# A change to a kernel

A Trainium2 kernel in Tile. Each change is traced through the code before it is run; then its result is given, and at the end why.

## The inputs

From the reference program:

~~~python
kernel_name = 'mk_macaron_d1_jaxref_r4_484ca6'
~~~

The reference program's inputs, by name, type and shape:

~~~text
L0_attn_x: float32 [32, 512, 256]
L0_attn_Wq: float32 [256, 256]
L0_attn_Wk: float32 [256, 256]
L0_attn_Wv: float32 [256, 256]
L0_attn_Wf: float32 [256, 256]
L0_attn_g_norm_w: float32 [64]
L0_attn_Wo: float32 [256, 256]
L0_ffn_m1: float32 [256, 64]
L0_ffn_m2: float32 [64, 16, 64]
L0_ffn_mb: float32 [16, 64]
L0_ffn_w1: float32 [256, 16, 64]
L0_ffn_w2: float32 [64, 16, 256]
L0_ffn_b2: float32 [256]
~~~

## The kernel

This version passes the check below. Parts that the changes do not touch are left out, as marked.

~~~python
from contextlib import ExitStack
import concourse.bass as bass
import concourse.tile as tile
from concourse import mybir
from concourse._compat import with_exitstack
F32 = mybir.dt.float32
F32R = mybir.dt.float32r
BF16 = mybir.dt.bfloat16
I32 = mybir.dt.int32
AF = mybir.ActivationFunctionType
ALU = mybir.AluOpType
AX = mybir.AxisListType
PSUM = bass.MemoryType.PSUM
P = 128
LN_EPS = 1e-5
NORM_EPS = 1e-5
ROUND = 1.5 * 2.0**14
ROUND2 = 1.5 * 2.0**24
BIG = 2.0**120
F_MAX = 2.0**36
E_MAX = 2.0**98
NLV = 7
SF = 0
SE = NLV + 1
NSLOT = NLV + 2
def _tables():
# ... lines 27 to 57 left out
    }
def _late(ap, lv):
    names = "abc"[: len(ap.shape) - 1]
    outer = " ".join(names)
    h = 1 if lv == 0 else 1 << (lv - 1)
    v = ap.rearrange(f"{outer} (n u h) -> {outer} n u h", u=2, h=h)
    idx = tuple([slice(None)] * (len(names) + 1) + [0 if lv == 0 else 1])
    return v[idx]
class _Engine:
    def __init__(self, plan, name, real):
        self.plan, self.name, self.real = plan, name, real
    def __getattr__(self, method):
        def record(*args, **kw):
            self.plan.record(self.name, method, getattr(self.real, method), args, kw)
        return record
class Plan:
    ACROSS = {"tensor": 197.0, "vector": 150.0, "scalar": 170.0, "gpsimd": 130.0, "sync": 2000.0}
    WITHIN = {"tensor": 0.0, "vector": 127.0, "scalar": 143.0, "gpsimd": 130.0, "sync": 2000.0}
    DMA_BYTES = 180.0
    def __init__(self, nc):
        self.ops = []
        self.preds = []
        self.rank = []
        self.touched = {}
        self.users = {}
        self.heads = {}
        self.slots = {}
        self.at = None
        for name in ("tensor", "vector", "scalar", "gpsimd", "sync"):
            setattr(self, name, _Engine(self, name, getattr(nc, name)))
    @staticmethod
    def free_range(ap):
        dims = list(ap.ap)
        row = dims[0][0]
        first = ap.offset % row if row else ap.offset
        return first, first + sum(abs(s) * (n - 1) for s, n in dims[1:])
    @staticmethod
    def width(ap):
        n = 1
        for k in list(ap.shape)[1:]:
            n *= k
        return n
    def cost(self, engine, method, out, ins, kw, accum):
        if engine == "sync":
            sb = [a for a in [out, *ins] if a.space == bass.MemoryType.SB][0]
            size = 2 if sb.dtype == BF16 else 4
            return max(650.0, self.width(sb) * list(sb.shape)[0] * size / self.DMA_BYTES)
        if method in ("memset", "preload_act_table_set"):
            return 200.0
        n = max(self.width(a) for a in [out, *ins] if a is not None)
        in_psum = any(a.space == PSUM for a in [out, *ins])
        ptrs = sum(self.width(a) == 1 for a in ins) + accum
        if engine == "tensor":
            k = self.width(out)
            if method == "transpose":
                return 110.0
            if out.dtype == F32 and ins[0].dtype == F32:
                if list(out.shape)[0] > 64:
                    return max(212.0, k * 4 / 2.4 + 5)
                return k * 4 / 4.8 + 38
            return max(100.0 if ins[0].dtype == F32R else 56.0, k / 2.4 + 2.5)
        if engine == "vector":
            if method in ("tensor_copy", "tensor_scalar", "tensor_scalar_mul") and not in_psum:
                return n / 1.92 + 50 + 50 * ptrs
            return n / 0.96 + 68
        if engine == "scalar":
            return n / 1.2 + (51 if in_psum else 93) + 93 * ptrs
        if method == "tensor_scalar":
            return n * 0.85 + 100
        return n * 2.1 + 90
    def record(self, engine, method, call, args, kw):
# ... lines 129 to 143 left out
        for ap, writes in [(a, False) for a in ins] + [(a, True) for a in outs]:
            if ap.space not in (PSUM, bass.MemoryType.SB):
                continue
            t = ap.tensor.name
            lo, hi = (0, 1 << 30) if ap.space == PSUM else self.free_range(ap)
            if t not in self.touched:
                self.touched[t] = []
                self.users[t] = set()
# ... lines 152 to 175 left out
        for (_, bufs), tiles in self.slots.items():
# ... lines 177 to 231 left out
    def issue(self, tc):
        with tc.manual_schedule():
            for i in self.order():
                _, call, args, kw, _ = self.ops[i]
                call(*args, **kw)
# ... lines 237 to 260 left out
):
    nc = plan = Plan(tc.nc)
    NB, T, DM = x.shape
    H, DK = 4, 64
    NP = H // 2
    NCH = T // P
    KC = DM // P
    D1, D2 = mb.shape
    FF = D1 * D2
    NFC = FF // P
    DL = m1.shape[1]
    TU = 2 * P
    NU = T // TU
    G = 512 // D2
    def bc(ap, axis, n):
        a = ap.unsqueeze(axis)
        shape = list(a.shape)
        shape[axis] = n
        return a.to_broadcast(shape)
    cp = ctx.enter_context(tc.tile_pool(name="const", bufs=1))
    fast = ctx.enter_context(ExitStack())
    def pool(stack, name, bufs=1, psum=False):
        if psum:
            return stack.enter_context(tc.tile_pool(name=name, bufs=bufs, space=PSUM))
        return stack.enter_context(tc.tile_pool(name=name, bufs=bufs))
    fp, sp, kp = (pool(fast, n) for n in ("ffn", "seq", "chunk"))
    ps_m, ps_f, ps_a, ps_s = (
        pool(fast, n, k, True) for n, k in (("ps_m", 2), ("ps_f", 3), ("ps_a", 2), ("ps_s", 1))
    )
    xs = {}
    def load_x(b):
        t = sp.tile([P, NCH, DM], F32, tag="x", name=f"x_{b}", bufs=4)
        nc.sync.dma_start(out=t, in_=x[b].rearrange("(c p) d -> p c d", p=P))
        xs[b] = t
    def split(name, shape, src_load, tag, pool, bufs=1):
        st = pool.tile(shape, F32, tag=tag, name=f"st_{name}", bufs=bufs)
        src_load(st)
        hl = cp.tile([shape[0], 2] + shape[1:], F32R, tag=name, name=f"{name}_hl")
        nc.scalar.copy(hl[:, 0], st)
        nc.vector.tensor_sub(hl[:, 1], st, hl[:, 0])
        return hl
    ident = cp.tile([P, P], F32, tag="ident", name="ident")
    nc.sync.dma_start(out=ident, in_=ident_d)
    load_x(0)
    m1_hl = split(
        "m1", [P, KC, 2, DL],
        lambda st: [
            nc.sync.dma_start(out=st[:, :, u, :], in_=m1.rearrange("(kc p) l -> p kc l", p=P))
            for u in range(2)
        ], "xT", fp, 3,
    )
    m2_st = fp.tile([P, FF], F32, tag="hT", name="m2_st", bufs=2)
    for u in range(2):
        nc.sync.dma_start(out=m2_st[u * DL : (u + 1) * DL], in_=m2.rearrange("l a b -> l (a b)"))
    m2_a = cp.tile([P, FF], F32R, tag="m2a", name="m2_a")
    nc.scalar.copy(m2_a, m2_st)
    m2_b = cp.tile([DL + 2, FF], F32R, tag="m2b", name="m2_b")
    nc.vector.tensor_sub(m2_b[0:DL], m2_st[0:DL], m2_a[0:DL])
    mb_st = fp.tile([DL + 2, FF], F32, tag="hT", name="mb_st", bufs=2)
    mb_hi = fp.tile([DL + 2, FF], F32R, tag="eqT", name="mb_hi", bufs=3)
# ... lines 321 to 324 left out
    rows = slice(DL, DL + 2)
    nc.scalar.copy(mb_hi[rows], mb_st[rows])
    sel = cp.tile([DL + 2, 1], F32, tag="sel", name="sel")
# ... lines 328 to 331 left out
    sgn = cp.tile([DL + 2, 1], F32, tag="sgn", name="sgn")
    nc.vector.tensor_scalar(sgn[rows], sel[rows], 2.0, -1.0, ALU.mult, ALU.add)
    nc.vector.tensor_scalar(m2_b[rows], m2_b[rows], sgn[rows], None, ALU.mult)
    pick_f = kp.tile([P, P], F32, tag="aw", name="pick_f", bufs=5)
    nc.sync.dma_start(out=pick_f, in_=pick_d)
    pick = cp.tile([P, P], BF16, tag="pick", name="pick")
    nc.vector.tensor_copy(pick, pick_f)
    w1_hl = split(
        "w1", [P, KC, FF],
        lambda st: nc.sync.dma_start(out=st, in_=w1.rearrange("(kc p) a b -> p kc (a b)", p=P)),
        "hT", fp, 2,
    )
    w2_v = w2.rearrange("b (c u) m -> u b c m", u=2)
    w2_hl = split(
        "w2", [P, NFC, DM],
        lambda st: [
            nc.sync.dma_start(out=st[u * D2 : (u + 1) * D2], in_=w2_v[u]) for u in range(2)
        ], "hT", fp, 2,
    )
    hb2 = cp.tile([P, DM], F32, tag="hb2", name="hb2")
    nc.sync.dma_start(out=hb2, in_=b2.unsqueeze(0).to_broadcast([P, DM]))
    nc.vector.tensor_scalar_mul(hb2, hb2, 0.5)
    def proj(w):
        return lambda st: nc.sync.dma_start(out=st, in_=w.rearrange("(kc p) e -> p kc e", p=P))
    wq_hl = split("wq", [P, KC, DM], proj(wq), "qT", sp)
    wk_hl = split("wk", [P, KC, DM], proj(wk), "kT", sp)
    def load_vf(st):
        nc.sync.dma_start(out=st[:, :, 0:DM], in_=wv.rearrange("(kc p) e -> p kc e", p=P))
        nc.sync.dma_start(out=st[:, :, DM:], in_=wf.rearrange("(kc p) e -> p kc e", p=P))
    wvf_hl = split("wvf", [P, KC, 2 * DM], load_vf, "v", sp)
    gw = cp.tile([P, 1], F32, tag="gw", name="gw")
    for u in range(2):
        nc.sync.dma_start(out=gw[u * DK : (u + 1) * DK], in_=g_norm_w.unsqueeze(1))
    def load_wo(st):
        nc.sync.dma_start(out=st, in_=wo.rearrange("(kc p) e -> p kc e", p=P))
        nc.vector.tensor_scalar(st, st, gw, None, ALU.mult)
    wo_hl = split("wo", [P, KC, DM], load_wo, "ktok", sp)
    cum_st = sp.tile([P, 4, P], F32, tag="L", name="cum_st")
    nc.sync.dma_start(out=cum_st, in_=cum_d)
    cum = cp.tile([P, 4, P], F32R, tag="cum", name="cum")
    nc.scalar.copy(cum, cum_st)
    causal = cp.tile([P, P], F32, tag="causal", name="causal")
    nc.sync.dma_start(out=causal, in_=causal_d)
    one = cp.tile([P, 1], F32, tag="one", name="one")
    nc.gpsimd.memset(one, 1.0)
    eighth = cp.tile([P, 2], F32, tag="eighth", name="eighth")
# ... lines 378 to 380 left out
    run = cp.tile([P, 8], F32, tag="run", name="run")
    nc.gpsimd.memset(run, 0.0)
    eqs, lr2s = [], []
    for n in range(2):
        t = cp.tile([P, D1, D2], BF16, tag=f"eq{n}", name=f"eq{n}")
        nc.gpsimd.memset(t.rearrange("p g d -> p (g d)"), 1.0)
        eqs.append(t)
        t = cp.tile([DL + 2, TU], F32R, tag=f"lr2{n}", name=f"lr2{n}")
        nc.gpsimd.memset(t.bitcast(F32), 1.0)
        lr2s.append(t)
    st = ps_s.tile([P, 2, NP, 2, DK], F32, tag="st", name="st")
    nc.vector.memset(st.rearrange("p i a u m -> p (i a u m)"), 0.0)
    def inv_sqrt(pool, var, n, scale, eps, name):
        v = pool.tile([P, n], F32, tag="rs_v", name=f"rsv_{name}", bufs=2)
        nc.vector.tensor_scalar(v, var, scale, eps, ALU.mult, ALU.add)
        return newton(pool, v, n, name)
    def newton(pool, v, n, name):
        y = pool.tile([P, n], F32, tag="rs_y", name=f"rsy_{name}", bufs=2)
        a = pool.tile([P, n], F32, tag="rs_a", name=f"rsa_{name}", bufs=2)
        nc.scalar.activation(y, v, AF.Ln)
        nc.scalar.activation(y, y, AF.Exp, scale=-0.5)
        nc.vector.tensor_mul(a, y, y)
        nc.vector.scalar_tensor_tensor(a, a, -0.5, v, ALU.mult, ALU.mult)
        nc.vector.scalar_tensor_tensor(y, a, 1.5, y, ALU.add, ALU.mult)
        return y
    def norm(xt, pool, name):
        st = pool.tile([P, NCH, 6], F32, tag="ln_st", name=f"st_{name}", bufs=2)
        mv = pool.tile([P, NCH, 2], F32, tag="ln_mv", name=f"mv_{name}", bufs=2)
        for c in range(NCH):
            nc.vector.bn_stats(st[:, c, :], xt[:, c, :])
            nc.vector.bn_aggr(mv[:, c, :], st[:, c, :])
        rstd = inv_sqrt(pool, mv[:, :, 1], NCH, 1.0, LN_EPS, name)
        nmr = pool.tile([P, NCH], F32, tag="ln_nmr", name=f"nmr_{name}", bufs=2)
        nc.vector.scalar_tensor_tensor(nmr, mv[:, :, 0], -1.0, rstd, ALU.mult, ALU.mult)
        return nmr, rstd
    def norm_transposed(xt, nmr, rstd, c0, hi, lo, psum, tag, name):
        pt = psum.tile([P, KC, 2, P], F32, tag=tag, name=f"pxT_{name}")
        for n in range(2):
            c = c0 + n
            xn = kp.tile([P, DM], F32, tag="xn", name=f"xn_{name}_{c}", bufs=2)
            nc.scalar.activation(
                xn, xt[:, c, :], AF.Identity, bias=nmr[:, c : c + 1], scale=rstd[:, c : c + 1]
            )
            for kc in range(KC):
                nc.tensor.transpose(pt[:, kc, n, :], xn[:, kc * P : (kc + 1) * P], ident)
        ptv = pt.rearrange("p k n t -> p k (n t)")
        nc.scalar.copy(hi, ptv)
        nc.vector.tensor_sub(lo, ptv, hi)
    def mm3(o, ws, xs_, first=True, last=True, **kw):
        n = len(ws)
        for i in range(n):
            (wh, wl), (xh, xl) = ws[i], xs_[i]
            for j, (a, b_) in enumerate(((wh, xh), (wh, xl), (wl, xh))):
                nc.tensor.matmul(
                    o, a, b_, start=(first and i == 0 and j == 0),
                    stop=(last and i == n - 1 and j == 2), **kw,
                )
    n_eq, n_lr = [0], [0]
    def ffn_a(unit):
        xt, name, u, lnorm = unit["x"], unit["name"], unit["u"], unit["norm"]
# ... lines 441 to 443 left out
        nmr, rstd = lnorm[0]
        c0 = u * 2
        nm = f"{name}_{u}"
        xT = fp.tile([P, 2, KC, TU], F32R, tag="xT", name=f"xT_{nm}", bufs=3)
        unit["xT"] = xT
        norm_transposed(xt, nmr, rstd, c0, xT[:, 0], xT[:, 1], ps_m, "ps", nm)
        nc.gpsimd.tensor_add(xt[:, c0 : c0 + 2, :], xt[:, c0 : c0 + 2, :], bc(hb2, 1, 2))
        yield 440
        pl = ps_m.tile([P, TU], F32, tag="ps", name=f"pl_{nm}")
# ... lines 453 to 457 left out
        lr = fp.tile([P, TU], F32R, tag="lr", name=f"lr_{nm}", bufs=2)
# ... lines 459 to 464 left out
        eqT = fp.tile([P, NFC, TU], BF16, tag="eqT", name=f"eqT_{nm}", bufs=3)
        unit["eqT"] = eqT
        for n in range(2):
            eq = eqs[n_eq[0] % 2]
            n_eq[0] += 1
            for hf in range(FF // 512):
                pm = ps_m.tile([P, G, D2], F32, tag="ps", name=f"pm_{nm}_{n}_{hf}")
# ... lines 472 to 476 left out
                mx = fp.tile([P, G], F32, tag="mx", name=f"mx_{nm}_{n}_{hf}", bufs=2)
# ... lines 478 to 486 left out
    def ffn_w1(unit):
        xT, eqT = unit["xT"], unit["eqT"]
        nm = f"{unit['name']}_{unit['u']}"
        hT = fp.tile([P, 2, NFC, TU], F32R, tag="hT", name=f"hT_{nm}", bufs=2)
        unit["hT"] = hT
        for f2 in range(0, NFC, 2):
            pd = ps_f.tile([P, 2, TU], F32, tag="ps", name=f"pd_{nm}_{f2}")
            for i in range(2):
                fc = f2 + i
                fcols = slice(fc * P, (fc + 1) * P)
                nc.tensor.matmul(pd[:, i, :], pick, eqT[:, fc, :], start=True, stop=False)
                mm3(
                    pd[:, i, :],
                    [(w1_hl[:, 0, kc, fcols], w1_hl[:, 1, kc, fcols]) for kc in range(KC)],
                    [(xT[:, 0, kc], xT[:, 1, kc]) for kc in range(KC)], first=False,
                )
            hi, lo = hT[:, 0, f2 : f2 + 2, :], hT[:, 1, f2 : f2 + 2, :]
            nc.scalar.activation(hi, pd, AF.Relu)
            nc.vector.scalar_tensor_tensor(lo, pd, 0.0, hi, ALU.max, ALU.subtract)
            yield 1530
    def ffn_w2(unit):
        xt, hT, c0 = unit["x"], unit["hT"], unit["u"] * 2
        nm = f"{unit['name']}_{unit['u']}"
        po = ps_f.tile([P, 2, DM], F32, tag="ps", name=f"po_{nm}")
        for n in range(2):
            tok = slice(n * P, (n + 1) * P)
            mm3(
                po[:, n, :], [(hT[:, 0, fc, tok], hT[:, 1, fc, tok]) for fc in range(NFC)],
                [(w2_hl[:, 0, fc], w2_hl[:, 1, fc]) for fc in range(NFC)],
            )
            yield 2620
        nc.vector.scalar_tensor_tensor(
            xt[:, c0 : c0 + 2, :], po, 0.5, xt[:, c0 : c0 + 2, :], ALU.mult, ALU.add
        )
        if unit["last"]:
            b = unit["b"]
            nc.sync.dma_start(
                out=out[b].rearrange("(c p) d -> p c d", p=P)[:, c0 : c0 + 2, :],
                in_=xt[:, c0 : c0 + 2, :],
            )
    def project_out(xt, o, rs, name):
        o_v = o.rearrange("p c (h e) -> p (c h) e", e=DK)
        oT = sp.tile([P, 2, KC, T], F32R, tag="X", name=f"oT_{name}")
        for u in range(NU):
            hs = slice(u * 2 * H, (u + 1) * 2 * H)
            nc.vector.tensor_tensor(o_v[:, hs], o_v[:, hs], bc(rs[:, hs], 2, DK), ALU.mult)
            pt = ps_a.tile([P, KC, 2, P], F32, tag="ps", name=f"poT_{name}_{u}")
            for n in range(2):
                for kc in range(KC):
                    nc.tensor.transpose(
                        pt[:, kc, n, :], o[:, 2 * u + n, kc * P : (kc + 1) * P], ident
                    )
            ptv = pt.rearrange("p k n t -> p k (n t)")
            tok = slice(u * TU, (u + 1) * TU)
            nc.scalar.copy(oT[:, 0, :, tok], ptv)
            nc.vector.tensor_sub(oT[:, 1, :, tok], ptv, oT[:, 0, :, tok])
            yield 440
        for u in range(NU):
            py = ps_a.tile([P, 2, DM], F32, tag="ps", name=f"py_{name}_{u}")
            for n in range(2):
                tok = slice((2 * u + n) * P, (2 * u + n + 1) * P)
                mm3(
                    py[:, n, :], [(oT[:, 0, kc, tok], oT[:, 1, kc, tok]) for kc in range(KC)],
                    [(wo_hl[:, 0, kc], wo_hl[:, 1, kc]) for kc in range(KC)],
                )
            nc.vector.tensor_add(
                xt[:, 2 * u : 2 * u + 2, :], py, xt[:, 2 * u : 2 * u + 2, :]
            )
            yield 1310
    def attention(b):
        xt = xs[b]
        nmr, rstd = norm(xt, sp, f"a{b}")
        yield 0
        X = sp.tile([P, 2, KC, T], F32R, tag="X", name=f"X_{b}")
        for u in range(NU):
            tok = slice(u * TU, (u + 1) * TU)
            norm_transposed(
                xt, nmr, rstd, 2 * u, X[:, 0, :, tok], X[:, 1, :, tok], ps_a, "ps", f"a{b}_{u}"
            )
            yield 440
        kT = sp.tile([P, NP, T], F32, tag="kT", name=f"kT_{b}")
        qT = sp.tile([P, NP, T], F32, tag="qT", name=f"qT_{b}")
        v = sp.tile([P, NCH, DM], F32, tag="v", name=f"v_{b}")
        L = sp.tile([P, NCH, DM], F32, tag="L", name=f"L_{b}")
        sums = sp.tile([P, 8], F32, tag="sums", name=f"sums_{b}", bufs=2)
        n_sum = NCH
        def project(w_hl, is_q, pr):
            cols = slice(pr * P, (pr + 1) * P)
            pp = ps_a.tile([P, T], F32, tag="ps", name=f"pqk_{b}_{pr}_{is_q}")
# ... lines 576 to 579 left out
            sg = sp.tile([P, T], F32, tag="sg", name=f"sg_{b}_{pr}_{is_q}", bufs=1)
# ... lines 581 to 587 left out
            else:
                nc.vector.tensor_mul(kT[:, pr, :], pp, sg)
        for c in range(NCH):
            pvf = ps_a.tile([P, 2 * DM], F32, tag="ps", name=f"pvf_{b}_{c}")
# ... lines 592 to 601 left out
        for pr in range(NP):
            project(wk_hl, False, pr)
            yield 1300
        for pr in range(NP):
# ... lines 606 to 608 left out
        Lhl = sp.tile([P, 2, NCH, DM], F32R, tag="X", name=f"Lhl_{b}")
# ... lines 610 to 617 left out
        ktok = sp.tile([P, NCH, DM], F32, tag="ktok", name=f"ktok_{b}")
        for c2 in range(0, NCH, 2):
            pk = ps_a.tile([P, 2, DM], F32, tag="ps", name=f"pk_{b}_{c2}")
            for c in range(2):
                for pr in range(NP):
                    nc.tensor.transpose(
                        pk[:, c, pr * P : (pr + 1) * P],
                        kT[:, pr, (c2 + c) * P : (c2 + c + 1) * P], ident,
                    )
            nc.scalar.copy(ktok[:, c2 : c2 + 2, :], pk)
            yield 440
        ep = sp.tile([P, NCH, DM], F32, tag="ep", name=f"ep_{b}")
        sd = sp.tile([P, NCH, DM], F32, tag="sd", name=f"sd_{b}")
        inner, outer = slice(1, 3), slice(0, 4, 3)
        for blocks, terms in (
            (inner, ([(1, 1)], [(0, 2)])), (outer, ([(1, 0), (3, 1)], [(0, 3), (2, 2)]))
        ):
            pc = ps_a.tile([P, 2, DM], F32, tag="ps", name=f"pc_{b}_{len(terms[0])}")
# ... lines 636 to 643 left out
            hl = sp.tile([P, 2, 2, DM], F32, tag="t1", name=f"hl_{b}_{len(terms[0])}")
# ... lines 645 to 647 left out
            for d, sign in ((e, -0.125), (g, 0.125)):
                t = sp.tile([P, 2, DM], F32, tag="sg", name=f"el_{b}_{len(terms[0])}_{sign}")
# ... lines 650 to 659 left out
        o = sp.tile([P, NCH, DM], F32, tag="t1", name=f"o_{b}")
        lsum = sp.tile([P, NCH, H], F32, tag="lsum", name=f"lsum_{b}", bufs=2)
        sts = [None]
        for c in range(NCH - 1):
# ... lines 664 to 672 left out
            t = kp.tile([P, 2, NP, P], F32, tag="sts", name=f"sts_{b}_{c}", bufs=2)
# ... lines 674 to 676 left out
        def block(c):
            tok = slice(c * P, (c + 1) * P)
            nm = f"{b}_{c}"
            def by_pairs(po_, a_, m_, q_, i_):
                for pr in range(NP):
                    if c > 0:
                        nc.tensor.matmul(
                            po_[:, pr * P : (pr + 1) * P], q_[:, pr], sts[c][:, i_, pr, :],
                            start=True, stop=False,
                        )
                    for u in range(2):
                        hc = slice((2 * pr + u) * DK, (2 * pr + u + 1) * DK)
                        for i in range(2):
                            nc.tensor.matmul(
                                po_[i * 64 : (i + 1) * 64, hc],
                                a_[u][:, pr, i * 64 : (i + 1) * 64], m_[:, c, hc],
                                start=(c == 0), stop=(c == 0 or u == 1),
                            )
            def token_pairs(k_, q_, name):
                res = []
                for u in range(2):
                    r = slice(u * DK, (u + 1) * DK)
                    pp = ps_a.tile([P, NP, P], F32, tag="ps", name=f"p{name}_{nm}_{u}")
                    for pr in range(NP):
                        nc.tensor.matmul(
                            pp[:, pr, :], k_[r, pr], q_[r, pr], start=True, stop=True
                        )
                    m = kp.tile([P, NP, P], F32, tag="aw", name=f"{name}_{nm}_{u}", bufs=5)
                    nc.vector.tensor_tensor(m, pp, bc(causal, 1, NP), ALU.mult)
                    res.append(m)
                return res
            a = token_pairs(kT[:, :, tok], qT[:, :, tok], "a")
            psd = ps_a.tile([P, NP, P], F32, tag="ps", name=f"psd_{nm}")
            for pr in range(NP):
                nc.tensor.transpose(psd[:, pr, :], sd[:, c, pr * P : (pr + 1) * P], ident)
            sdT = kp.tile([P, NP, P], F32, tag="sdT", name=f"sdT_{nm}", bufs=2)
            nc.scalar.copy(sdT, psd)
            yield 1090
            px = ps_a.tile([P, DM], F32, tag="ps", name=f"px_{nm}")
            by_pairs(px, a, sd, qT[:, :, tok], 0)
            p = kp.tile([P, H, DK], F32, tag="p", name=f"p_{nm}", bufs=2)
            pf = p.rearrange("p h m -> p (h m)")
            nc.vector.tensor_mul(pf, px, ep[:, c, :])
            nmx = kp.tile([P, H], F32, tag="nmx", name=f"nmx_{nm}", bufs=2)
# ... lines 721 to 728 left out
            ppT = ps_a.tile([P, NP, P], F32, tag="ps", name=f"ppT_{nm}")
            for pr in range(NP):
                nc.tensor.transpose(ppT[:, pr, :], pf[:, pr * P : (pr + 1) * P], ident)
            pT = kp.tile([P, NP, P], F32, tag="pT", name=f"pT_{nm}", bufs=2)
            nc.scalar.copy(pT, ppT)
            yield 220
            w = token_pairs(sdT, pT, "w")
            yield 870
            po = ps_a.tile([P, DM], F32, tag="ps", name=f"poa_{nm}")
# ... lines 738 to 753 left out
        sq = sp.tile([P, NCH, DM], F32, tag="ep", name=f"sq_{b}")
        nc.gpsimd.tensor_mul(sq, o, o)
        ss = sp.tile([P, NCH * H], F32, tag="ss", name=f"ss_{b}", bufs=2)
# ... lines 757 to 760 left out
        l2 = sp.tile([P, NCH * H], F32, tag="l2", name=f"l2_{b}", bufs=2)
# ... lines 762 to 766 left out
    def attention_any(xt):
        nmr, rstd = norm(xt, sp, "any")
        X = sp.tile([P, 2, KC, T], F32R, tag="X", name="X")
        for u in range(NU):
            tok = slice(u * TU, (u + 1) * TU)
            norm_transposed(
                xt, nmr, rstd, 2 * u, X[:, 0, :, tok], X[:, 1, :, tok], ps_a, "ps", f"any{u}"
            )
        kT = sp.tile([P, NP, T], F32, tag="kT", name="kT")
        for pr in range(NP):
            cols = slice(pr * P, (pr + 1) * P)
            for w_hl in (wq_hl, wk_hl):
                pp = ps_a.tile([P, 512], F32, tag="ps", name="pqk")
# ... lines 780 to 783 left out
                sg = sp.tile([P, T], F32, tag="sg", name="sg")
# ... lines 785 to 797 left out
        v = sp.tile([P, NCH, DM], F32, tag="v", name="v")
        g8 = sp.tile([P, NCH, DM], F32, tag="g8", name="g8")
        s = sp.tile([P, NCH, DM], F32, tag="s", name="s")
        for c in range(NCH):
            pvf = ps_a.tile([P, 512], F32, tag="ps", name="pvf")
# ... lines 803 to 815 left out
        sT = sp.tile([P, NP, T], F32, tag="sT", name=f"sT", bufs=1)
        k = sp.tile([P, NCH, DM], F32, tag="k", name=f"k", bufs=1)
        for pr in range(NP):
            pt = ps_a.tile([P, 512], F32, tag="ps", name=f"psT_{pr}")
# ... lines 820 to 824 left out
        for c2 in range(0, NCH - 1, 2):
            pk = ps_a.tile([P, 2, DM], F32, tag="ps", name=f"pk_{c2}")
# ... lines 827 to 833 left out
        o = sp.tile([P, NCH, DM], F32, tag="o", name=f"o", bufs=1)
        hk = hv = None
        for c in range(NCH):
# ... lines 837 to 839 left out
            d = kp.tile([P, NSLOT * DM + P], F32, tag="d", name=f"d_{nm}", bufs=1)
            for s0 in range(0, NSLOT, 2):
                pd = ps_a.tile([P, 512], F32, tag="ps", name=f"pdl_{nm}_{s0}")
# ... lines 843 to 862 left out
            dT = kp.tile([P, NP, NLV + 1, P], F32, tag="dT", name=f"dT_{nm}", bufs=1)
            for pr in range(NP):
                for hf in range(2):
                    pd = ps_a.tile([P, 512], F32, tag="ps", name=f"pdT_{nm}_{pr}_{hf}")
# ... lines 867 to 875 left out
            sd = kp.tile([P, NLV + 1, DM], F32, tag="sd", name=f"sd_{nm}", bufs=1)
            nc.gpsimd.tensor_mul(sd, dd[:, 0 : NLV + 1, :], bc(s[:, c, :], 1, NLV + 1))
            sdT = kp.tile([P, NP, NLV, P], F32, tag="sdT", name=f"sdT_{nm}", bufs=1)
            nc.gpsimd.tensor_mul(sdT, dT[:, :, 0:NLV, :], bc(sT[:, :, tok], 2, NLV))
            pa = ps_a.tile([P, H, P], F32, tag="ps", name=f"pa_{nm}")
# ... lines 881 to 885 left out
            for l0 in range(0, NLV + 1, 2):
                a = kp.tile([P, 2, H, P], F32, tag="a", name=f"a_{nm}_{l0}", bufs=2)
# ... lines 888 to 890 left out
                px = ps_a.tile([P, 2, DM], F32, tag="ps", name=f"px_{nm}_{l0}")
# ... lines 892 to 920 left out
            p = kp.tile([P, H, DK], F32, tag="p", name=f"p_{nm}", bufs=2)
            pf = p.rearrange("p h m -> p (h m)")
            nc.gpsimd.tensor_add(pf, dd[:, 1, :], dd[:, 2, :])
            mx = kp.tile([P, H], F32, tag="amx", name=f"amx_{nm}", bufs=2)
# ... lines 925 to 927 left out
            sm = kp.tile([P, H], F32, tag="asm", name=f"asm_{nm}", bufs=2)
# ... lines 929 to 931 left out
            ppT = ps_a.tile([P, NP, P], F32, tag="ps", name=f"ppT_{nm}")
            for pr in range(NP):
                nc.tensor.transpose(ppT[:, pr, :], pf[:, pr * P : (pr + 1) * P], ident)
            pT = kp.tile([P, NP, P], F32, tag="pT", name=f"pT_{nm}", bufs=1)
            nc.scalar.copy(pT, ppT)
            end = kp.tile([P, NP], F32, tag="end", name=f"end_{nm}", bufs=2)
# ... lines 938 to 940 left out
            for l0 in range(0, NLV + 1, 4):
                pw = ps_r.tile([P, H, 4, P // 2], F32, tag="pw", name=f"pw_{nm}_{l0}")
# ... lines 943 to 960 left out
            po = ps_a.tile([P, DM], F32, tag="ps", name=f"poa_{nm}")
# ... lines 962 to 974 left out
            if not last_c:
                pu = ps_a.tile([P, 4, DK], F32, tag="ps", name=f"pu_{nm}")
# ... lines 977 to 985 left out
                hk_n = kp.tile([P, NP, DK], F32, tag="hk", name=f"hk_{nm}", bufs=2)
# ... lines 987 to 1003 left out
        ss = sp.tile([P, NCH * H], F32, tag="ss", name="ss")
        sq = sp.tile([P, NCH, DM], F32, tag="s", name="sq")
# ... lines 1006 to 1009 left out
        for _ in project_out(xt, o, inv_sqrt(sp, ss, NCH * H, 1.0 / DK, NORM_EPS, "o"), "any"):
            pass
    def units(name, b, last):
        lnorm = []
        return [
            {"x": xs[b], "b": b, "name": f"{name}{b}", "u": u, "norm": lnorm, "last": last}
            for u in range(NU)
        ]
    def chain(*gens):
        for g in gens:
            yield from g
    def merge(*streams):
        live = [[0.0, total, g] for total, g in streams if total]
        while live:
            s_ = min(live, key=lambda z: z[0] / z[1])
            r_ = next(s_[2], None)
            if r_ is None:
                live.remove(s_)
            else:
                s_[0] += r_ + 1.0
    A_COST = 440 + 650 + 4 * 432
    B_COST = 4 * 1530 + 2 * 2620
    ATT_COST = 36000
    pend = []
    def ffn_b(unit):
        g1 = ffn_w1(unit)
        g2 = ffn_w2(pend.pop(0)) if pend else iter(())
        for i in range(4):
            yield next(g1)
            if i % 2 == 1:
                r_ = next(g2, None)
                if r_ is not None:
                    yield r_
        for r_ in chain(g1, g2):
            yield r_
        pend.append(unit)
    def flush_b():
        while pend:
            yield from ffn_w2(pend.pop(0))
    def run_a(us):
        for u in us:
            yield from ffn_a(u)
    def run_b(us, flush):
        for u in us:
            yield from ffn_b(u)
        if flush:
            yield from flush_b()
# ... lines 1057 to 1074 left out
    for _ in run_a(fu[0]):
# ... lines 1076 to 1078 left out
    for _ in ffn_stream([(fu[0], fu.get(1))]):
        pass
    for _ in flush_b():
# ... lines 1082 to 1096 left out
    for _ in flush_b():
        pass
    gu = units("g", NB - 1, True)
    for _ in run_a(gu):
        pass
    for _ in run_b(gu, True):
        pass
    over = sp.tile([P, 8], F32, tag="sums", name="over", bufs=2)
    nc.vector.tensor_scalar(over[:, 0:NCH], run[:, 0:NCH], F_MAX, None, ALU.is_gt)
    nc.vector.tensor_scalar(over[:, NCH:], run[:, NCH:], E_MAX, None, ALU.is_gt)
    any_ = cp.tile([P, 1], F32, tag="any", name="any_")
    nc.vector.tensor_reduce(any_, over, AX.X, ALU.add)
    pn = ps_a.tile([1, 1], F32, tag="ps", name="pn")
    nc.tensor.matmul(pn, any_, one, start=True, stop=True)
    again = cp.tile([1, 1], I32, tag="again", name="again")
# ... lines 1112 to 1118 left out
    with tc.If(redo > 0), ExitStack() as slow:
        rp = pool(slow, "redo")
        tri = rp.tile([P, NSLOT, P], F32, tag="tri", name="tri")
        nc.sync.dma_start(out=tri, in_=tri_d)
        am = rp.tile([P, NLV + 1, P], F32, tag="am", name="am")
        nc.sync.dma_start(out=am, in_=am_d)
        ones = rp.tile([P, DK], F32, tag="ones", name="ones")
        nc.gpsimd.memset(ones, 1.0)
        q_bd = rp.tile([P, NP, NCH, 2, P], F32, tag="qbd", name="q_bd")
        nc.gpsimd.memset(q_bd.rearrange("p a c u t -> p (a c u t)"), 0.0)
        p_at, hv_bd = [], []
        for n in range(2):
            t = rp.tile([P, H, P], F32, tag=f"pat{n}", name=f"p_at{n}")
            nc.gpsimd.memset(t.rearrange("p h t -> p (h t)"), 0.0)
            p_at.append(t)
        for n in range(3):
            t = rp.tile([P, NP, P], F32, tag=f"hvbd{n}", name=f"hv_bd{n}")
            nc.gpsimd.memset(t.rearrange("p h t -> p (h t)"), 0.0)
            hv_bd.append(t)
        with tc.For_i(0, NB) as b:
            xt = rp.tile([P, NCH, DM], F32, tag="x", name="x_any")
            def rows_of(ap):
                return ap[bass.ds(b, 1)].rearrange("o (c p) d -> p (o c) d", p=P)
            nc.sync.dma_start(out=xt, in_=rows_of(x))
            def ffn_any(name):
                nonlocal fp, kp, ps_m, ps_f
                lnorm = []
                with ExitStack() as stack:
                    fp, kp = pool(stack, f"{name}_f"), pool(stack, f"{name}_k")
                    ps_m, ps_f = (pool(stack, f"{name}_{i}", 2, True) for i in "mf")
                    for u in range(NU):
                        unit = {"x": xt, "name": name, "u": u, "norm": lnorm, "last": False}
                        for g in (ffn_a(unit), ffn_w1(unit), ffn_w2(unit)):
                            for _ in g:
                                pass
# ... lines 1154 to 1160 left out
_INS = [
# ... lines 1162 to 1164 left out
def kernel(**inputs):
# ... lines 1166 to 1171 left out
    for name, a in named:
# ... lines 1173 to 1175 left out
        args.append(nc.dram_tensor(f"in_{name}_dram", a.shape, dt, kind="ExternalInput").ap())
    shape = arrays["in_L0_attn_x_dram"].shape
    args.append(nc.dram_tensor("out_0_dram", shape, F32, kind="ExternalOutput").ap())
# ... lines 1179 to 1183 left out
~~~

## The check

Each version is built for the chip and then run in the instruction-level simulator with its race detector on. The run must end, and the outputs must be finite and agree with the reference within bounds. A version can fail by a data race, a semaphore race, a deadlock, NaN or inf, wrong values, a read of memory that it has not written, or a refusal by the build. The simulator fills memory that was never written with NaN and refuses most reads of bytes that still belong to an earlier tile. Tile gives a tile its slot at its first write; tiles of one tag take their slots in the order in which the code first writes them, while other ready work may be reordered; a deadlock over slots is found when the kernel is built.

## Change 1, to the kernel above

~~~diff
--- before.py
+++ after.py
@@ -7,6 +7,7 @@
 F32R = mybir.dt.float32r
 BF16 = mybir.dt.bfloat16
 I32 = mybir.dt.int32
+U16 = mybir.dt.uint16
 AF = mybir.ActivationFunctionType
 ALU = mybir.AluOpType
 AX = mybir.AxisListType
@@ -90,7 +91,9 @@
         dims = list(ap.ap)
         row = dims[0][0]
         first = ap.offset % row if row else ap.offset
-        return first, first + sum(abs(s) * (n - 1) for s, n in dims[1:])
+        size = 2 if ap.dtype in (BF16, U16) else 4
+        last = first + sum(abs(s) * (n - 1) for s, n in dims[1:])
+        return first * size, (last + 1) * size - 1
     @staticmethod
     def width(ap):
         n = 1
@@ -100,7 +103,7 @@
     def cost(self, engine, method, out, ins, kw, accum):
         if engine == "sync":
             sb = [a for a in [out, *ins] if a.space == bass.MemoryType.SB][0]
-            size = 2 if sb.dtype == BF16 else 4
+            size = 2 if sb.dtype in (BF16, U16) else 4
             return max(650.0, self.width(sb) * list(sb.shape)[0] * size / self.DMA_BYTES)
         if method in ("memset", "preload_act_table_set"):
             return 200.0
@@ -142,10 +145,11 @@
             ins = [a for a in ins if a is not accum]
         preds = {}
         for ap, writes in [(a, False) for a in ins] + [(a, True) for a in outs]:
-            if ap.space not in (PSUM, bass.MemoryType.SB):
+            if not hasattr(ap.tensor, "tag_meta"):
                 continue
             t = ap.tensor.name
-            lo, hi = (0, 1 << 30) if ap.space == PSUM else self.free_range(ap)
+            by_range = ap.space == bass.MemoryType.SB
+            lo, hi = self.free_range(ap) if by_range else (0, 1 << 30)
             if t not in self.touched:
                 self.touched[t] = []
                 self.users[t] = set()
@@ -279,11 +283,12 @@
         return a.to_broadcast(shape)
     cp = ctx.enter_context(tc.tile_pool(name="const", bufs=1))
     fast = ctx.enter_context(ExitStack())
-    def pool(stack, name, bufs=1, psum=False):
+    def pool(stack, name, bufs=1, psum=False, space=PSUM):
         if psum:
-            return stack.enter_context(tc.tile_pool(name=name, bufs=bufs, space=PSUM))
+            return stack.enter_context(tc.tile_pool(name=name, bufs=bufs, space=space))
         return stack.enter_context(tc.tile_pool(name=name, bufs=bufs))
     fp, sp, kp = (pool(fast, n) for n in ("ffn", "seq", "chunk"))
+    dp = pool(fast, "dram", 1, True, bass.MemoryType.DRAM)
     ps_m, ps_f, ps_a, ps_s = (
         pool(fast, n, k, True) for n, k in (("ps_m", 2), ("ps_f", 3), ("ps_a", 2), ("ps_s", 1))
     )
@@ -292,31 +297,34 @@
         t = sp.tile([P, NCH, DM], F32, tag="x", name=f"x_{b}", bufs=4)
         nc.sync.dma_start(out=t, in_=x[b].rearrange("(c p) d -> p c d", p=P))
         xs[b] = t
-    def split(name, shape, src_load, tag, pool, bufs=1):
-        st = pool.tile(shape, F32, tag=tag, name=f"st_{name}", bufs=bufs)
-        src_load(st)
+    def split(name, shape, src_load, tag, pool, bufs=1, pieces=1):
         hl = cp.tile([shape[0], 2] + shape[1:], F32R, tag=name, name=f"{name}_hl")
-        nc.scalar.copy(hl[:, 0], st)
-        nc.vector.tensor_sub(hl[:, 1], st, hl[:, 0])
+        n = shape[1] // pieces
+        for i in range(pieces):
+            st = pool.tile([shape[0], n] + shape[2:], F32, tag=tag, name=f"st_{name}{i}", bufs=bufs)
+            part = slice(i * n, (i + 1) * n)
+            src_load(st, part)
+            nc.scalar.copy(hl[:, 0, part], st)
+            nc.vector.tensor_sub(hl[:, 1, part], st, hl[:, 0, part])
         return hl
     ident = cp.tile([P, P], F32, tag="ident", name="ident")
     nc.sync.dma_start(out=ident, in_=ident_d)
     load_x(0)
     m1_hl = split(
         "m1", [P, KC, 2, DL],
-        lambda st: [
+        lambda st, _: [
             nc.sync.dma_start(out=st[:, :, u, :], in_=m1.rearrange("(kc p) l -> p kc l", p=P))
             for u in range(2)
         ], "xT", fp, 3,
     )
-    m2_st = fp.tile([P, FF], F32, tag="hT", name="m2_st", bufs=2)
+    m2_st = fp.tile([P, FF], F32, tag="hT", name="m2_st", bufs=6)
     for u in range(2):
         nc.sync.dma_start(out=m2_st[u * DL : (u + 1) * DL], in_=m2.rearrange("l a b -> l (a b)"))
     m2_a = cp.tile([P, FF], F32R, tag="m2a", name="m2_a")
     nc.scalar.copy(m2_a, m2_st)
     m2_b = cp.tile([DL + 2, FF], F32R, tag="m2b", name="m2_b")
     nc.vector.tensor_sub(m2_b[0:DL], m2_st[0:DL], m2_a[0:DL])
-    mb_st = fp.tile([DL + 2, FF], F32, tag="hT", name="mb_st", bufs=2)
+    mb_st = fp.tile([DL + 2, FF], F32, tag="hT", name="mb_st", bufs=6)
     mb_hi = fp.tile([DL + 2, FF], F32R, tag="eqT", name="mb_hi", bufs=3)
     for r in range(2):
         nc.sync.dma_start(
@@ -338,31 +346,34 @@
     nc.vector.tensor_copy(pick, pick_f)
     w1_hl = split(
         "w1", [P, KC, FF],
-        lambda st: nc.sync.dma_start(out=st, in_=w1.rearrange("(kc p) a b -> p kc (a b)", p=P)),
-        "hT", fp, 2,
+        lambda st, part: nc.sync.dma_start(
+            out=st, in_=w1.rearrange("(kc p) a b -> p kc (a b)", p=P)[:, part]
+        ),
+        "hT", fp, 6, 2,
     )
     w2_v = w2.rearrange("b (c u) m -> u b c m", u=2)
     w2_hl = split(
         "w2", [P, NFC, DM],
-        lambda st: [
-            nc.sync.dma_start(out=st[u * D2 : (u + 1) * D2], in_=w2_v[u]) for u in range(2)
-        ], "hT", fp, 2,
+        lambda st, part: [
+            nc.sync.dma_start(out=st[u * D2 : (u + 1) * D2], in_=w2_v[u][:, part])
+            for u in range(2)
+        ], "hT", fp, 6, 2,
     )
     hb2 = cp.tile([P, DM], F32, tag="hb2", name="hb2")
     nc.sync.dma_start(out=hb2, in_=b2.unsqueeze(0).to_broadcast([P, DM]))
     nc.vector.tensor_scalar_mul(hb2, hb2, 0.5)
     def proj(w):
-        return lambda st: nc.sync.dma_start(out=st, in_=w.rearrange("(kc p) e -> p kc e", p=P))
+        return lambda st, _: nc.sync.dma_start(out=st, in_=w.rearrange("(kc p) e -> p kc e", p=P))
     wq_hl = split("wq", [P, KC, DM], proj(wq), "qT", sp)
     wk_hl = split("wk", [P, KC, DM], proj(wk), "kT", sp)
-    def load_vf(st):
+    def load_vf(st, _):
         nc.sync.dma_start(out=st[:, :, 0:DM], in_=wv.rearrange("(kc p) e -> p kc e", p=P))
         nc.sync.dma_start(out=st[:, :, DM:], in_=wf.rearrange("(kc p) e -> p kc e", p=P))
     wvf_hl = split("wvf", [P, KC, 2 * DM], load_vf, "v", sp)
     gw = cp.tile([P, 1], F32, tag="gw", name="gw")
     for u in range(2):
         nc.sync.dma_start(out=gw[u * DK : (u + 1) * DK], in_=g_norm_w.unsqueeze(1))
-    def load_wo(st):
+    def load_wo(st, _):
         nc.sync.dma_start(out=st, in_=wo.rearrange("(kc p) e -> p kc e", p=P))
         nc.vector.tensor_scalar(st, st, gw, None, ALU.mult)
     wo_hl = split("wo", [P, KC, DM], load_wo, "ktok", sp)
@@ -413,19 +424,28 @@
         nmr = pool.tile([P, NCH], F32, tag="ln_nmr", name=f"nmr_{name}", bufs=2)
         nc.vector.scalar_tensor_tensor(nmr, mv[:, :, 0], -1.0, rstd, ALU.mult, ALU.mult)
         return nmr, rstd
-    def norm_transposed(xt, nmr, rstd, c0, hi, lo, psum, tag, name):
-        pt = psum.tile([P, KC, 2, P], F32, tag=tag, name=f"pxT_{name}")
+    def halves(ap):
+        names = "abc"[: len(ap.shape) - 1]
+        outer = " ".join(names)
+        return ap.bitcast(U16).rearrange(f"{outer} (d h) -> {outer} h d", h=2)
+    def transposed(out, planes, rows, name):
+        n, cols = rows
+        d = dp.tile([n, 2, cols], U16, tag=f"t{n}", name=f"d_{name}", bufs=3)
+        nc.sync.dma_start(out=d.rearrange("(n p) h e -> p n h e", p=P), in_=planes)
+        nc.sync.dma_start_transpose(out=out.bitcast(U16), in_=d.rearrange("n h e -> (n h) e"))
+    def norm_transposed(xt, nmr, rstd, c0, hi, lo, name):
+        planes = kp.tile([P, 2, 2, DM], U16, tag="xpl", name=f"xpl_{name}", bufs=2)
         for n in range(2):
             c = c0 + n
             xn = kp.tile([P, DM], F32, tag="xn", name=f"xn_{name}_{c}", bufs=2)
             nc.scalar.activation(
                 xn, xt[:, c, :], AF.Identity, bias=nmr[:, c : c + 1], scale=rstd[:, c : c + 1]
             )
-            for kc in range(KC):
-                nc.tensor.transpose(pt[:, kc, n, :], xn[:, kc * P : (kc + 1) * P], ident)
-        ptv = pt.rearrange("p k n t -> p k (n t)")
-        nc.scalar.copy(hi, ptv)
-        nc.vector.tensor_sub(lo, ptv, hi)
+            nc.scalar.copy(planes[:, n], halves(xn))
+        xf = kp.tile([P, KC, 2 * P], F32, tag="xTf", name=f"xTf_{name}", bufs=2)
+        transposed(xf, planes, (2 * P, DM), name)
+        nc.scalar.copy(hi, xf)
+        nc.gpsimd.tensor_sub(lo, xf, hi)
     def mm3(o, ws, xs_, first=True, last=True, **kw):
         n = len(ws)
         for i in range(n):
@@ -446,9 +466,9 @@
         nm = f"{name}_{u}"
         xT = fp.tile([P, 2, KC, TU], F32R, tag="xT", name=f"xT_{nm}", bufs=3)
         unit["xT"] = xT
-        norm_transposed(xt, nmr, rstd, c0, xT[:, 0], xT[:, 1], ps_m, "ps", nm)
+        norm_transposed(xt, nmr, rstd, c0, xT[:, 0], xT[:, 1], nm)
         nc.gpsimd.tensor_add(xt[:, c0 : c0 + 2, :], xt[:, c0 : c0 + 2, :], bc(hb2, 1, 2))
-        yield 440
+        yield 0
         pl = ps_m.tile([P, TU], F32, tag="ps", name=f"pl_{nm}")
         mm3(
             pl, [(m1_hl[:, 0, kc].rearrange("p u l -> p (u l)"),
@@ -487,8 +507,7 @@
     def ffn_w1(unit):
         xT, eqT = unit["xT"], unit["eqT"]
         nm = f"{unit['name']}_{unit['u']}"
-        hT = fp.tile([P, 2, NFC, TU], F32R, tag="hT", name=f"hT_{nm}", bufs=2)
-        unit["hT"] = hT
+        unit["hT"] = []
         for f2 in range(0, NFC, 2):
             pd = ps_f.tile([P, 2, TU], F32, tag="ps", name=f"pd_{nm}_{f2}")
             for i in range(2):
@@ -500,7 +519,9 @@
                     [(w1_hl[:, 0, kc, fcols], w1_hl[:, 1, kc, fcols]) for kc in range(KC)],
                     [(xT[:, 0, kc], xT[:, 1, kc]) for kc in range(KC)], first=False,
                 )
-            hi, lo = hT[:, 0, f2 : f2 + 2, :], hT[:, 1, f2 : f2 + 2, :]
+            hT = fp.tile([P, 2, 2, TU], F32R, tag="hT", name=f"hT_{nm}_{f2}", bufs=6)
+            unit["hT"].append(hT)
+            hi, lo = hT[:, 0], hT[:, 1]
             nc.scalar.activation(hi, pd, AF.Relu)
             nc.vector.scalar_tensor_tensor(lo, pd, 0.0, hi, ALU.max, ALU.subtract)
             yield 1530
@@ -508,13 +529,16 @@
         xt, hT, c0 = unit["x"], unit["hT"], unit["u"] * 2
         nm = f"{unit['name']}_{unit['u']}"
         po = ps_f.tile([P, 2, DM], F32, tag="ps", name=f"po_{nm}")
-        for n in range(2):
-            tok = slice(n * P, (n + 1) * P)
-            mm3(
-                po[:, n, :], [(hT[:, 0, fc, tok], hT[:, 1, fc, tok]) for fc in range(NFC)],
-                [(w2_hl[:, 0, fc], w2_hl[:, 1, fc]) for fc in range(NFC)],
-            )
-            yield 2620
+        for f2 in range(0, NFC, 2):
+            h = hT[f2 // 2]
+            for n in range(2):
+                tok = slice(n * P, (n + 1) * P)
+                mm3(
+                    po[:, n, :], [(h[:, 0, i, tok], h[:, 1, i, tok]) for i in range(2)],
+                    [(w2_hl[:, 0, f2 + i], w2_hl[:, 1, f2 + i]) for i in range(2)],
+                    first=(f2 == 0 and n == 0), last=(f2 == NFC - 2), skip_group_check=True,
+                )
+            yield 1310
         nc.vector.scalar_tensor_tensor(
             xt[:, c0 : c0 + 2, :], po, 0.5, xt[:, c0 : c0 + 2, :], ALU.mult, ALU.add
         )
@@ -526,21 +550,19 @@
             )
     def project_out(xt, o, rs, name):
         o_v = o.rearrange("p c (h e) -> p (c h) e", e=DK)
+        opl = sp.tile([P, NCH, 2, DM], U16, tag="ep", name=f"opl_{name}")
+        of = sp.tile([P, KC, T], F32, tag="ktok", name=f"oTf_{name}")
         oT = sp.tile([P, 2, KC, T], F32R, tag="X", name=f"oT_{name}")
         for u in range(NU):
             hs = slice(u * 2 * H, (u + 1) * 2 * H)
+            blocks = slice(2 * u, 2 * u + 2)
             nc.vector.tensor_tensor(o_v[:, hs], o_v[:, hs], bc(rs[:, hs], 2, DK), ALU.mult)
-            pt = ps_a.tile([P, KC, 2, P], F32, tag="ps", name=f"poT_{name}_{u}")
-            for n in range(2):
-                for kc in range(KC):
-                    nc.tensor.transpose(
-                        pt[:, kc, n, :], o[:, 2 * u + n, kc * P : (kc + 1) * P], ident
-                    )
-            ptv = pt.rearrange("p k n t -> p k (n t)")
+            nc.scalar.copy(opl[:, blocks], halves(o[:, blocks, :]))
             tok = slice(u * TU, (u + 1) * TU)
-            nc.scalar.copy(oT[:, 0, :, tok], ptv)
-            nc.vector.tensor_sub(oT[:, 1, :, tok], ptv, oT[:, 0, :, tok])
-            yield 440
+            transposed(of[:, :, tok], opl[:, blocks], (TU, DM), f"o{name}_{u}")
+            nc.scalar.copy(oT[:, 0, :, tok], of[:, :, tok])
+            nc.gpsimd.tensor_sub(oT[:, 1, :, tok], of[:, :, tok], oT[:, 0, :, tok])
+            yield 0
         for u in range(NU):
             py = ps_a.tile([P, 2, DM], F32, tag="ps", name=f"py_{name}_{u}")
             for n in range(2):
@@ -561,11 +583,12 @@
         for u in range(NU):
             tok = slice(u * TU, (u + 1) * TU)
             norm_transposed(
-                xt, nmr, rstd, 2 * u, X[:, 0, :, tok], X[:, 1, :, tok], ps_a, "ps", f"a{b}_{u}"
+                xt, nmr, rstd, 2 * u, X[:, 0, :, tok], X[:, 1, :, tok], f"a{b}_{u}"
             )
             yield 440
         kT = sp.tile([P, NP, T], F32, tag="kT", name=f"kT_{b}")
         qT = sp.tile([P, NP, T], F32, tag="qT", name=f"qT_{b}")
+        kpl = sp.tile([P, NP, 2, T], U16, tag="ep", name=f"kpl_{b}")
         v = sp.tile([P, NCH, DM], F32, tag="v", name=f"v_{b}")
         L = sp.tile([P, NCH, DM], F32, tag="L", name=f"L_{b}")
         sums = sp.tile([P, 8], F32, tag="sums", name=f"sums_{b}", bufs=2)
@@ -587,6 +610,7 @@
                 )
             else:
                 nc.vector.tensor_mul(kT[:, pr, :], pp, sg)
+                nc.scalar.copy(kpl[:, pr], halves(kT[:, pr, :]))
         for c in range(NCH):
             pvf = ps_a.tile([P, 2 * DM], F32, tag="ps", name=f"pvf_{b}_{c}")
             tok = slice(c * P, (c + 1) * P)
@@ -616,16 +640,7 @@
         s = L
         yield 0
         ktok = sp.tile([P, NCH, DM], F32, tag="ktok", name=f"ktok_{b}")
-        for c2 in range(0, NCH, 2):
-            pk = ps_a.tile([P, 2, DM], F32, tag="ps", name=f"pk_{b}_{c2}")
-            for c in range(2):
-                for pr in range(NP):
-                    nc.tensor.transpose(
-                        pk[:, c, pr * P : (pr + 1) * P],
-                        kT[:, pr, (c2 + c) * P : (c2 + c + 1) * P], ident,
-                    )
-            nc.scalar.copy(ktok[:, c2 : c2 + 2, :], pk)
-            yield 440
+        transposed(ktok, kpl, (DM, T), f"k{b}")
         ep = sp.tile([P, NCH, DM], F32, tag="ep", name=f"ep_{b}")
         sd = sp.tile([P, NCH, DM], F32, tag="sd", name=f"sd_{b}")
         inner, outer = slice(1, 3), slice(0, 4, 3)
@@ -657,6 +672,11 @@
             nc.vector.tensor_mul(g, g, s[:, blocks])
             yield 440 if blocks is inner else 900
         nc.vector.tensor_max(run, run, sums)
+        dpl = sp.tile([P, NCH, 2, DM], U16, tag="t1", name=f"dpl_{b}")
+        for c2 in range(0, NCH, 2):
+            nc.scalar.copy(dpl[:, c2 : c2 + 2], halves(sd[:, c2 : c2 + 2, :]))
+        sdT = sp.tile([P, 2, KC, T], F32R, tag="X", name=f"sdT_{b}").bitcast(F32)[:, 0]
+        transposed(sdT, dpl, (T, DM), f"s{b}")
         o = sp.tile([P, NCH, DM], F32, tag="t1", name=f"o_{b}")
         lsum = sp.tile([P, NCH, H], F32, tag="lsum", name=f"lsum_{b}", bufs=2)
         sts = [None]
@@ -706,12 +726,7 @@
                     res.append(m)
                 return res
             a = token_pairs(kT[:, :, tok], qT[:, :, tok], "a")
-            psd = ps_a.tile([P, NP, P], F32, tag="ps", name=f"psd_{nm}")
-            for pr in range(NP):
-                nc.tensor.transpose(psd[:, pr, :], sd[:, c, pr * P : (pr + 1) * P], ident)
-            sdT = kp.tile([P, NP, P], F32, tag="sdT", name=f"sdT_{nm}", bufs=2)
-            nc.scalar.copy(sdT, psd)
-            yield 1090
+            yield 870
             px = ps_a.tile([P, DM], F32, tag="ps", name=f"px_{nm}")
             by_pairs(px, a, sd, qT[:, :, tok], 0)
             p = kp.tile([P, H, DK], F32, tag="p", name=f"p_{nm}", bufs=2)
@@ -732,7 +747,7 @@
             pT = kp.tile([P, NP, P], F32, tag="pT", name=f"pT_{nm}", bufs=2)
             nc.scalar.copy(pT, ppT)
             yield 220
-            w = token_pairs(sdT, pT, "w")
+            w = token_pairs(sdT[:, :, tok], pT, "w")
             yield 870
             po = ps_a.tile([P, DM], F32, tag="ps", name=f"poa_{nm}")
             by_pairs(po, w, v, pT, 1)
@@ -770,7 +785,7 @@
         for u in range(NU):
             tok = slice(u * TU, (u + 1) * TU)
             norm_transposed(
-                xt, nmr, rstd, 2 * u, X[:, 0, :, tok], X[:, 1, :, tok], ps_a, "ps", f"any{u}"
+                xt, nmr, rstd, 2 * u, X[:, 0, :, tok], X[:, 1, :, tok], f"any{u}"
             )
         kT = sp.tile([P, NP, T], F32, tag="kT", name="kT")
         for pr in range(NP):
@@ -1027,8 +1042,8 @@
                 live.remove(s_)
             else:
                 s_[0] += r_ + 1.0
-    A_COST = 440 + 650 + 4 * 432
-    B_COST = 4 * 1530 + 2 * 2620
+    A_COST = 650 + 4 * 432
+    B_COST = 4 * 1530 + 4 * 1310
     ATT_COST = 36000
     pend = []
     def ffn_b(unit):
@@ -1036,10 +1051,9 @@
         g2 = ffn_w2(pend.pop(0)) if pend else iter(())
         for i in range(4):
             yield next(g1)
-            if i % 2 == 1:
-                r_ = next(g2, None)
-                if r_ is not None:
-                    yield r_
+            r_ = next(g2, None)
+            if r_ is not None:
+                yield r_
         for r_ in chain(g1, g2):
             yield r_
         pend.append(unit)
@@ -1118,6 +1132,7 @@
     )
     with tc.If(redo > 0), ExitStack() as slow:
         rp = pool(slow, "redo")
+        dp = pool(slow, "redo_d", 1, True, bass.MemoryType.DRAM)
         tri = rp.tile([P, NSLOT, P], F32, tag="tri", name="tri")
         nc.sync.dma_start(out=tri, in_=tri_d)
         am = rp.tile([P, NLV + 1, P], F32, tag="am", name="am")
~~~

### Trace

1. The hunks in order.
 - `U16` is added. `free_range` now returns bytes. `cost` knows U16. `record` tracks every tensor with `tag_meta`, and takes whole-tile ranges outside SBUF.
 - `pool` gets `space`, and a DRAM pool `dp` opens.
 - `split` moves in pieces. Tag `hT` goes to 6 slots. w1 and w2 load in two pieces, and the other loaders take a second argument.
 - `halves` and `transposed` are new. `norm_transposed` goes through tags `xpl`, `t256`, `xTf`.
 - `ffn_w1` makes four `hT` tiles. `ffn_w2` runs f2 outermost in one bank.
 - `project_out` uses `opl` (tag ep) and `of` (tag ktok).
 - `attention` gets `kpl` (ep), `dpl` (t1), `sdT` (X). `block` loses its psd transposes.
 - `A_COST`, `B_COST`, `ffn_b` and a redo `dp` change.

2. Sizes. The `1530` cost runs four times, so NFC = 8 and FF = 1024. DM = 256 gives KC = 2. D2 = 64 follows from `m2_st`/`w2` filling 128 partitions with two halves. X has T = 512, NCH = 4.

3. `free_range`. Does a U16 view overlap its F32 tile correctly? A U16 AP counts offset and row in 2-byte elements, and `first * size` gives bytes. F32 element 3 gives 12 to 15, and its U16 view 6 to 7 also gives 12 to 15. BF16 tiles use 2, all other tiles shown 4. The ranges agree.

4. `split` pieces. For w1, st is [P,1,1024], `hl[:, 0, part]` is [P,1,1024], and the source slice `[:, part]` cuts kc. For w2, st is [P,4,256] and `w2_v[u][:, part]` cuts c to 4. All of w1_hl and w2_hl is written over i = 0, 1. With pieces=1, part covers the axis, and m1, wq, wk, wvf, wo load whole. The stages are 4096 bytes each, as are `m2_st` and `mb_st`.

5. `hT` slots. A tile [P,2,2,256] is 4096 bytes, six of them. Unit 0 leaves four tiles in use. In `ffn_b` of unit 1, trip 0 writes the fifth, then `ffn_w2` f2=0 reads old tile 0. Trip 1 takes the sixth, and w2 reads old tile 1. Trip 2 takes old tile 0's slot, whose last reader is already recorded. Trip 3 takes old tile 1's. Four remain for the next unit, so no first write waits for a later-recorded reader. A w2 cycle over slots is closed by this order; the body of `order` is left out.

6. `po` in one bank: 2 × 256 × 4 = 2048 bytes. Does n=1 lose its start? At f2=0, n=0, j=0 `start=True` clears the bits of the bank. Columns 256 to 511 then find clear bits and overwrite, as the Trainium skill's PSUM page gives for one first_mm per bank with disjoint columns. f2 = 2, 4, 6 add with start false. A second start would have wiped n=0's bits, but `first=(f2 == 0 and n == 0)` excludes it. Could the plan move n=1 ahead of n=0? PSUM range is `(0, 1 << 30)`, so the writes conflict; the edge itself is in left-out lines. The reader waits for all writes of `po`. `ps_f` has three slots: one `po` and two `pd`, enough in recorded order. The generator finishes through `chain(g1, g2)`.

7. `halves`. For xn [P,256]: bitcast [P,512], `(d h) -> h d` gives [P,2,256] with h=0 the low half. `planes[:, n]` is [P,2,256]. Values below 65536 come back exact. For o, 3-D, the output is [P,2,2,256], matching `opl[:, blocks]`.

8. `transposed` for x. d is [256,2,256], written as p n h e from planes [P,2,2,256]. The view (n h) e is [512,256], 2-byte. Its transpose is 256 × 512, folded to [128,2,512], which is `xf.bitcast(U16)`. Column 2n+h holds half h of token n, so the F32 words reassemble as xf[p,kc,n] = x[n, kc·128+p]. It matches the old `pt` layout. SBUF destination, 2-byte elements, HWDGE queue, rows a multiple of 16: the listed limits hold. The skill names bf16 and fp16; whether uint16 passes the builder is not shown, though the move is of bits.

9. `k`: kpl [P,2,2,512], d [256,2,512], view [512,512], out ktok [128,4,512] in U16, so ktok[t,c,d]. `sd`: d [512,2,256], view [1024,256], out sdT [128,2,1024]. Hence sdT[j,pr,t], and `sdT[:, :, tok]` is [P,2,128], the old shape. `kpl[:, pr]` is filled in the k branch for both pr before the DMA. `of[:, :, tok]` gives [P,2,512] in U16, also fitting.

10. Does the transposing DMA see the DRAM bytes landed? The DMA page warns that one queue does not order a later read after an earlier write. d is a pool tile, so Tile puts the completion wait between them. The plan, too, now records it through `tag_meta`. All transposes issue from `nc.sync`, one stream, so the two-stream corruption does not arise.

11. Single-slot tags. ep: kpl, then ep after kpl's DMA, then sq, then opl; the recorded order puts `transposed(ktok, kpl...)` before `ep`. sq's reader should lie in 757 to 760, left out. t1: both hl, dpl, o; o is first written after dpl's DMA. X: X, Lhl, sdT, oT; sdT's last read is `token_pairs` of c=3, before project_out. ktok: its state use lies in the chunk loop, partly left out, before `of`. Printed lines show no crossing.

12. `nc.gpsimd.tensor_sub(lo, xf, hi)` has only SBUF operands now, so GpSimd is legal. hi is F32R written by ScalarE, lo F32R written by GpSimd.

13. Fast-region space: hT falls from 32768 to 24576, xpl and xTf add 4096 each, sdT in kp drops 2048. Net is 2048 fewer.

14. Redo space grows: xpl, xTf, ep, ktok add 16384. const is about 73984, rp 28416, sp 38912, kp about 47616, sum 188928. With 16384 it is 205312, plus about 1500 of small tiles, against about 212,800. It fits on the printed tiles. `transposed` closes over `dp`, rebound in the same scope to `redo_d`.

15. Weighing. Layouts, bits, slots and space close. The riskiest new access is the U16 crossbar transpose reading `d`, closed by the tile dependency on d and the single queue. What stays open is builder acceptance of that operand form. The forecast is that the version passes.

Verdict before the run: it passes the check (chance of passing: 75 in 100).

### Result

The version passed the check.

## Why change 1 passed

A near version read memory that it had not written, or went out of bounds:

~~~text
RuntimeError: Attempt to read data for sbuf tensor kT_0_240 (id: 127) accessed memory that's uninitialized
~~~

From that version to this one:

~~~diff
--- before.py
+++ after.py
@@ -92,5 +92,7 @@
         row = dims[0][0]
         first = ap.offset % row if row else ap.offset
-        return first, first + sum(abs(s) * (n - 1) for s, n in dims[1:])
+        size = 2 if ap.dtype in (BF16, U16) else 4
+        last = first + sum(abs(s) * (n - 1) for s, n in dims[1:])
+        return first * size, (last + 1) * size - 1
     @staticmethod
     def width(ap):
~~~

The place most easily broken is the new bit view `nc.scalar.copy(kpl[:, pr], halves(kT[:, pr, :]))`. Each half of `kT` is written as F32 and read as U16. `Plan` compares the ranges that `free_range` gives, then issues its own order under `tc.manual_schedule()`.

For pr = 1 the F32 write covers elements 512 to 1023, and the U16 read covers elements 1024 to 2047. With the near version's return value, in elements, these do not overlap. The plan then has no edge from `nc.vector.tensor_mul(kT[:, pr, :], pp, sg)` to the copy and may issue the copy first. Its run stopped on an uninitialized read of `kT_0_240`. The message names the tensor but not the pair, so pr = 1 is the likely one; for pr = 0 the read's elements 0 to 1023 still meet the write's 0 to 511.

`return first * size, (last + 1) * size - 1` puts both in bytes: 2048 to 4095 each. The edge exists and the write comes first. The same line covers the second halves of `sd` and `o`, read through `halves`; those were not run apart. The rule comes from the code, with `order` and part of `record` left out.

The run passed in the simulator; it settles nothing about the chip.

The trace in hindsight. The forecast was right. Step 3 decided it: it asked whether a U16 view overlaps its F32 tile, and closed it with `first * size` on element 3. It never tried kT's second half, and step 15 ranked the transpose reading `d` as riskiest instead, so the place that broke nearby was closed but not singled out.

False words: step 3, "BF16 tiles use 2, all other tiles shown 4"; U16 tiles such as `planes` and `kpl` also use 2. Step 2 takes D2 = 64 from `m2_st`; that tile's halves give DL = 64, and D2 comes from w2's stage. Step 4, "The stages are 4096 bytes each", holds for w1, w2 and wvf only: the stages of wq, wk and wo are 2048 bytes and that of m1 is 1024.

The slot and space sums recount correctly. The pass settles the doubt on U16 operands in the transposing DMA, for builder and simulator. Steps 5, 6 and 11 rested partly on left-out lines.

To carry over. When a change adds reads of a tile through a bitcast to another element size, check that the kernel's own overlap test compares bytes, and try it on a part that does not start at offset 0.
